# A change to a kernel

A Trainium2 kernel in raw Bass. Each change is traced through the code before it is run; then its result is given, and at the end why.

## The inputs

From the reference program:

~~~python
kernel_name = 'mk_gnn_ffn_d2_gnn_r8_9b8a14'
~~~

The reference program's inputs, by name, type and shape:

~~~text
x: float32 [1250, 512]
src: int32 [40000]
dst: int32 [40000]
L0_gnn_Ws_self: float32 [3, 512, 512]
L0_gnn_Ws_neigh: float32 [3, 512, 512]
L0_gnn_bs: float32 [3, 512]
L0_ffn_gate_w: float32 [16, 512]
L0_ffn_expert_bias: float32 [16]
L0_ffn_shared_gate_up: float32 [1024, 512]
L0_ffn_shared_down: float32 [512, 512]
L0_ffn_expert_gate_up: float32 [16, 1024, 512]
L0_ffn_expert_down: float32 [16, 512, 512]
L1_gnn_norm1_g: float32 [512]
L1_gnn_norm1_b: float32 [512]
L1_gnn_norm2_g: float32 [512]
L1_gnn_norm2_b: float32 [512]
L1_gnn_W_conv: float32 [512, 512]
L1_gnn_b_conv: float32 [512]
L1_gnn_Wq: float32 [512, 512]
L1_gnn_Wk: float32 [512, 512]
L1_gnn_Wv: float32 [512, 512]
L1_gnn_Wo: float32 [512, 512]
L1_gnn_proj: float32 [256, 64]
L1_ffn_input_patterns: float32 [256, 512]
L1_ffn_process_input_weights: float32 [1024, 256]
L1_ffn_process_values: float32 [1024, 256]
L1_ffn_output_input_weights: float32 [256, 256]
L1_ffn_output_patterns: float32 [256, 512]
~~~

## The kernel

This version passes the check below. Parts that the changes do not touch are left out, as marked.

~~~python
from contextlib import ExitStack
import concourse.bass as bass
import concourse.mybir as mybir
F32 = mybir.dt.float32
BF16 = mybir.dt.bfloat16
FP16 = mybir.dt.float16
I32 = mybir.dt.int32
U32 = mybir.dt.uint32
ALU = mybir.AluOpType
ACT = mybir.ActivationFunctionType
AX = mybir.AxisListType
N_TOK, D = 1250, 512
TP = 125
NT = N_TOK // TP
KD = D // 128
# ... lines 16 to 19 left out
RUNS = ECH // RUN
WIN = 40
KEYS = NT * WIN
PASSES = -(-N_TOK // WIN)
# ... lines 24 to 28 left out
NORM_EPS = 1e-5
# ... lines 30 to 37 stand in the diff
K_EPS = 1e-6
# ... lines 39 to 46 left out
    def up(self):
        self.n += 1
        return 1
def build(nc, a):
    with ExitStack() as ctx:
        def sb(name, shape, dt=F32):
            return ctx.enter_context(nc.sbuf_tensor("sb_" + name, shape, dt))[:]
        def sem(name):
            return ctx.enter_context(nc.semaphore(name))
# ... lines 56 to 59 left out
        adj_halves = a_reg[0:TP].bitcast(BF16).rearrange("p (s n h) -> p s n h", s=NT, h=2)
# ... lines 61 to 72 stand in the diff
        inv_deg = sb("inv_deg", [TP, NT])
# ... lines 74 to 92 left out
        slot_i = sb("slot_i", [TP, TOP_K, NT], I32)
        list_i = sb("list_i", [TP, NT, TOP_K], I32)
        tok_id = sb("tok_id", [TP, NT], I32)
# ... lines 96 to 111 stand in the diff
        dst_i = z_reg[0:TP, ECH:2 * ECH].bitcast(I32)
        tile_i = z_reg[0:TP, 2 * ECH:3 * ECH].bitcast(I32)
# ... lines 114 to 125 left out
        first_dst, base = (w_conv_flat[0:TP, 1600 + n * RUNS:1600 + (n + 1) * RUNS] for n in range(2))
# ... lines 127 to 137 left out
        self_sum = blk[0:TP, 1536:2560].rearrange("p (l d) -> p l d", d=D)
        gnn_parts = z_hi_mid + [htok_flat[:, 5 * D:].bitcast(BF16).rearrange("p (t n) -> p t n", n=D)]
# ... lines 140 to 148 stand in the diff
            return v.rearrange("p (t n) -> p t n", t=NT)
        aff, score, hot, prod = (by_tile(small(n)) for n in (0, 1, 2, 3))
        ones_hot = [by_tile(small(4 + k)) for k in range(TOP_K)]
        exp_iota, rank = by_tile(small(7)), by_tile(small(8))
        top8 = small(9)[:, 0:8 * NT].rearrange("p (t n) -> p t n", t=NT)
        top8_i = small(10)[:, 0:8 * NT].bitcast(U32).rearrange("p (t n) -> p t n", t=NT)
        top8_f = small(11)[:, 0:8 * NT].rearrange("p (t n) -> p t n", t=NT)
# ... lines 156 to 165 stand in the diff
        hid = blk[:, 1024:1536]
# ... lines 167 to 179 stand in the diff
        rows3 = blk[0:TP, 0:1536].rearrange("p (m d) -> p m d", d=D)
        attn = blk[:, 1536:2560].rearrange("p (t d) -> p t d", d=D)
# ... lines 182 to 235 left out
        bad_i = blk[0:1, 400:400 + NT].bitcast(I32)
# ... lines 237 to 244 stand in the diff
        list_zeroed, outs_filled, list_scattered = (sem(n) for n in ("list_zeroed", "outs_filled", "list_scattered"))
        ld_take = [sem(f"ld_take{r}") for r in range(NT)]
        out_stored = sem("out_stored")
        v_own, s_own, g_own = (sem(n) for n in ("vector_own", "scalar_own", "pool_own"))
# ... lines 249 to 255 left out
        deg_mm, deg_in, deg_turned, self_in, bias_added = (
            sem(n) for n in ("deg_mm", "deg_in", "deg_turned", "self_in", "bias_added"))
        ln_moments, ln_std, ln_out = (sem(n) for n in ("ln_moments", "ln_std", "ln_out"))
        turned, hT_in = sem("turned"), sem("hT_in")
        z_mm, z_hi, z_diff, z_mid, z_lo = (sem(n) for n in ("z_mm", "z_hi", "z_diff", "z_mid", "z_lo"))
# ... lines 261 to 278 stand in the diff
        DIAG_MM, KM_MM, KMAX_TURNED, K_BIAS_MM = 1, 9, 10, 11
        MEAN_W, HALF, V_ONES, DIAG, KM_READ, K_MAX8, K_DIAG, K_BIAS = 1, 4, 5, 6, 14, 15, 17, 19
        head_pe, head_vec, head_act = (sem("head_" + n) for n in ("pe", "vec", "act"))
# ... lines 282 to 340 left out
        v, s_, g_ = Count(), Count(), Count()
# ... lines 342 to 347 left out
        def turn_of(e, turn):
            return e.bass.s_assert_within(
                turn, 0, PASSES - 1,
                skip_runtime_bounds_check_because="there are PASSES turns at most")
        def run_of(e, run):
# ... lines 353 to 362 stand in the diff
            e.dma_start(x_res[0:112], x_dram[0:112]).then_inc(ld_x, 16)
            e.dma_start(x_res[112:TP], x_dram[112:TP]).then_inc(ld_x, 16)
            e.dma_start(blk[0:TP, 0:N_GNN * D], a["L0_gnn_bs"].partition_broadcast(TP)).then_inc(ld_w0, 16)
            e.dma_start(w_flat[:, 0:2 * KD * D], a["w_gnn"][:, 0:2 * KD * D]).then_inc(ld_w0, 16)
            e.dma_start(w_flat[:, 2 * KD * D:], a["w_gnn"][:, 2 * KD * D:]).then_inc(ld_w1, 16)
# ... lines 368 to 414 stand in the diff
            e.dma_start(n1[:, 0, :], a["L1_gnn_norm1_g"]).then_inc(ld_norms, 16)
# ... lines 416 to 431 left out
        def pool_take(e, i):
            for k in range(TOP_K):
                n = i * TOP_K + k
                r = n % NT
                if n >= NT:
                    e.wait_ge(take_added, n - NT + 1)
# ... lines 438 to 449 stand in the diff
            e.affine_select(out=ident, in_=ident, compare_op=ALU.not_equal, fill=1.0, base=0, pattern=[[-1, 128]],
                            channel_multiplier=1).then_inc(edge_pool, 1)
            e.iota(neg_iota, [[-1, TP]], base=0, channel_multiplier=0,
                   allow_small_or_imprecise_dtypes=True).then_inc(edge_pool, 1)
            e.iota(key_iota, [[1, KEYS]], base=0, channel_multiplier=0,
                   allow_small_or_imprecise_dtypes=True).then_inc(edge_pool, 1)
            e.iota(win_iota, [[WIN, PASSES - 1]], base=WIN, channel_multiplier=0,
                   allow_small_or_imprecise_dtypes=True).then_inc(edge_pool, 1)
# ... lines 458 to 466 left out
            e.wait_ge(node_sum, 3 * NT)
# ... lines 468 to 475 stand in the diff
            e.wait_ge(route_pool, TOK_IOTAS)
# ... lines 477 to 482 left out
            e.wait_ge(list_scattered, 16 * NT * TOP_K)
# ... lines 484 to 498 stand in the diff
                pool_take(e, i)
# ... lines 500 to 510 left out
            e.iota(iota16, [[1, 16]], base=0, channel_multiplier=0,
                   allow_small_or_imprecise_dtypes=True).then_inc(iota_ready, 1)
# ... lines 513 to 515 left out
        def act_silu(e, n):
# ... lines 517 to 520 left out
            e.activation(sil[:, n % 2, 0:w], psum[:, 2 + 2 * (n % 3), 0:w], ACT.Silu).then_inc(sil_ready, 1)
# ... lines 522 to 527 stand in the diff
                e.mul(qk[n // 2][:, 2 * (n % 2):2 * (n % 2) + 2, :].rearrange("p f n -> p (f n)"),
# ... lines 529 to 553 left out
        def scalar(e):
# ... lines 555 to 601 left out
                            act_std(e, 1, i)
# ... lines 603 to 610 stand in the diff
                e.copy(logits_t[:, o:o + w], psum[0:N_EXP, c % 2, 0:w]).then_inc(route_act, 1)
            e.wait_ge(route_pe, LOGITS_TURNED)
            e.activation(aff, psum[0:TP, 1, 0:NT * N_EXP].rearrange("p (t n) -> p t n", t=NT),
# ... lines 614 to 637 stand in the diff
# ... lines 638 to 640 left out
            e.wait_ge(experts_over, 1)
# ... lines 642 to 769 left out
        def vec_hidden(e, n):
            o, w, f = shared_steps[n]
            e.wait_ge(sil_ready, n + 1)
# ... lines 773 to 778 stand in the diff
                r = n % NT
                e.wait_ge(ld_take[r], 16 * (n // NT + 1))
                e.wait_ge(take_added, n)
                e.scalar_tensor_tensor(x_res[:, i, :], ring[:, r, :], gating[:, i, k:k + 1], x_res[:, i, :],
                                       ALU.mult, ALU.add).then_inc(take_added, 1)
# ... lines 784 to 887 left out
        def vector(e):
# ... lines 889 to 1071 left out
            e.tensor_tensor(picked, hot, ones_hot[2], ALU.add).then_inc(route_vec, 1)
# ... lines 1073 to 1093 stand in the diff
            e.wait_ge(route_vec, RANK_READ)
            for k in range(TOP_K):
                e.tensor_tensor(prod, ones_hot[k], rank, ALU.mult).then_inc(v_own, v.up())
                e.wait_ge(v_own, v.n)
                e.tensor_reduce(slot_f[:, :, k], prod, AX.X, ALU.add).then_inc(v_own, v.up())
# ... lines 1099 to 1129 stand in the diff
                    vec_normed(e, 2, i, htok[:, i, :])
# ... lines 1131 to 1284 left out
        def pe_shared_up(e, n):
            o, w, f = shared_steps[n]
            bg = 2 + 2 * (n % 3)
            w_gu, _ = expert_views(0)
# ... lines 1289 to 1296 left out
        def pe_turn_rows(e, g):
            e.wait_ge(s_row, g * 16 + 16)
            for k in range(KD):
                ins = e.transpose(psum[:, 0, k * 128:(k + 1) * 128], xg[:, k * 128:(k + 1) * 128], ident)
            ins.then_inc(s_xt, 1)
        def pe_turn_hidden(e, g, h):
            e.wait_ge(s_hid, g * 2 + h + 3)
            if h == 0:
                e.wait_ge(s_he, g * 2 + 2)
            for k in range(2):
# ... lines 1307 to 1314 stand in the diff
                for part in range(2):
                    if h == 1 and part == 1:
                        pe_turn_hidden(e, g, 0)
                    c = part * D_FF + h * HF
# ... lines 1319 to 1325 stand in the diff
                    pe_turn_hidden(e, g, 1)
                    pe_turn_rows(e, g + 1)
                if k % 2 == 0:
# ... lines 1329 to 1334 stand in the diff
                ins = e.matmul(psum[:, b, s * 256:(s + 1) * 256], qk[n][rows, h // 2, s * 128:(s + 1) * 128],
# ... lines 1336 to 1365 left out
        def tensor(e):
# ... lines 1367 to 1462 left out
            for i in range(NT):
# ... lines 1464 to 1470 stand in the diff
            e.wait_ge(route_pool, BEFORE)
# ... lines 1472 to 1475 left out
            group(e, psum[:, 0, 256:256 + N_EXP], [(ones_b, picked[:, j, :]) for j in range(NT)]).then_inc(route_pe, 1)
# ... lines 1477 to 1500 stand in the diff
                    e.wait_ge(hT_in, 4 * NT + DENSE_TILES)
                    e.wait_ge(ld_qkv, 16)
# ... lines 1503 to 1633 left out
        block = ctx.enter_context(nc.Block())
# ... lines 1635 to 1682 left out
~~~

## The check

Each version is built for the chip and then run in the instruction-level simulator with its race detector on. The run must end, and the outputs must be finite and agree with the reference within bounds. A version can fail by a data race, a semaphore race, a deadlock, NaN or inf, wrong values, a read of memory that it has not written, or a refusal by the build. The simulator fills memory that was never written with NaN and refuses most reads of bytes that still belong to an earlier tile.

## Change 1, to the kernel above

~~~diff
--- before.py
+++ after.py
@@ -30,8 +30,14 @@
 N_EXP, TOP_K, D_FF = 16, 3, 512
 HF = D_FF // 2
 SLOTS = 128
-MIN_BLOCKS = -(-N_TOK * TOP_K // SLOTS)
-MAX_BLOCKS = (N_TOK * TOP_K + N_EXP * SLOTS) // SLOTS
+UNIT = 32
+PER_BLOCK = SLOTS // UNIT
+MAX_UNITS = (N_TOK * TOP_K + N_EXP * (UNIT - 1)) // UNIT
+DUMMY = MAX_UNITS
+UNITS = MAX_UNITS + PER_BLOCK
+N_SLOTS = UNITS * UNIT
+FILL_FROM = N_SLOTS - 5 * SLOTS
+N_TURNS = N_EXP + 2
 W_UP = KD * 2 * D_FF
 HEADS, DH, M_FEAT, N_DENSE = 8, 64, 256, 256
 DENSE_TILES = -(-N_DENSE // TP)
@@ -61,12 +67,13 @@
         adj_lo, adj_hi = adj_halves[:, :, :, 0], adj_halves[:, :, :, 1]
         htok = sb("htok", [TP, NT, D])
         htok_flat = htok.rearrange("p t n -> p (t n)")
-        hT = sb("hT", [128, KD, N_TOK])
+        hT_conv = sb("hT_conv", [128, KD * N_TOK + KD * D])
+        hT = hT_conv[:, 0:KD * N_TOK].rearrange("p (k n) -> p k n", k=KD)
+        w_conv = hT_conv[:, KD * N_TOK:].rearrange("p (k n) -> p k n", k=KD)
         z_reg = sb("z_reg", [128, NT * D])
         z_hi_mid = [part.rearrange("p (t n) -> p t n", n=D)
                     for part in (z_reg[0:TP, 0:NT * D // 2].bitcast(BF16), z_reg[0:TP, NT * D // 2:].bitcast(BF16))]
         w_reg = sb("w_reg", [128, 2, 6 * 1024])
-        w_conv = sb("w_conv", [128, KD, D])
         w_conv_flat = w_conv.rearrange("p k n -> p (k n)")
         blk = sb("blk", [128, 3584])
         ident = sb("ident", [128, 128])
@@ -96,16 +103,16 @@
         picked = sb("picked", [TP, NT, N_EXP], BF16)
         before = sb("before", [TP, TP], BF16)
         ones_b = sb("ones_b", [TP, 128], BF16)
-        n_blk_i = sb("n_blk_i", [128, N_EXP + 1], I32)
-        n_blk_f = sb("n_blk_f", [128, N_EXP])
+        n_unit_i = sb("n_unit_i", [128, N_EXP], I32)
+        n_unit_f = sb("n_unit_f", [128, N_EXP])
         base_f = sb("base_f", [128, N_EXP])
         one16 = sb("one16", [128, N_EXP])
         sil = sb("sil", [128, 2, 418])
         n1 = sb("n1", [128, 2, KD])
         psum = ctx.enter_context(nc.psum_tensor("psum", [128, 8, 512], F32))
         rows_dram = nc.dram_tensor("rows", [N_TOK, D], F32).ap()
-        list_dram = nc.dram_tensor("slot_tokens", [MAX_BLOCKS * SLOTS, 1], I32).ap()
-        outs_dram = nc.dram_tensor("slot_outs", [MAX_BLOCKS * SLOTS, D], F32).ap()
+        list_dram = nc.dram_tensor("slot_tokens", [N_SLOTS, 1], I32).ap()
+        outs_dram = nc.dram_tensor("slot_outs", [N_SLOTS, D], F32).ap()
         x_dram = a["x"].rearrange("(t p) d -> p t d", p=TP)
         o_dram = a["out"].rearrange("(t p) d -> t p d", p=TP)
         src_i = z_reg[0:TP, 0:ECH].bitcast(I32)
@@ -140,9 +147,8 @@
         gnn_diff = htok[:, 3:5, :]
         normed = w_conv_flat[0:TP].rearrange("p (r n) -> p r n", r=4)
         rt = blk[0:TP, 16:16 + 2400]
-        zero_list = blk[:, 2600:2600 + MAX_BLOCKS].bitcast(I32)
+        zero_list = blk[:, 2600:2600 + N_SLOTS // 128].bitcast(I32)
         zero_rows = blk[:, 2660:3172]
-        SPARE = MAX_BLOCKS - MIN_BLOCKS
         def small(n, w=N_EXP * NT):
             return rt[:, n * w:(n + 1) * w]
         def by_tile(v):
@@ -156,10 +162,29 @@
         sel_aff = small(12)[:, 0:TOP_K * NT].rearrange("p (t n) -> p t n", t=NT)
         denom = small(12)[:, 40:40 + NT]
         slot_f = small(13)[:, 0:TOP_K * NT].rearrange("p (t n) -> p t n", t=NT)
-        blk_i = small(14)[:, 0:TOP_K * NT].bitcast(I32).rearrange("p (t n) -> p t n", t=NT)
-        blk_f = small(14)[:, 40:40 + TOP_K * NT].rearrange("p (t n) -> p t n", t=NT)
+        unit_i = small(14)[:, 0:TOP_K * NT].bitcast(I32).rearrange("p (t n) -> p t n", t=NT)
+        unit_f = small(14)[:, 40:40 + TOP_K * NT].rearrange("p (t n) -> p t n", t=NT)
         logits_t = htok_flat[0:N_EXP, 0:N_TOK]
         hid_s = z_reg[:, 0:KD * N_TOK].rearrange("p (k n) -> p k n", k=KD)
+        work = htok_flat[0:1, 1536:]
+        vals = work[:, 0:4 * N_EXP].rearrange("p (v n) -> p v n", v=4)
+        NUMBER, WHOLE, REST, FIRST = range(4)
+        kinds = work[:, 64:96].rearrange("p (a n) -> p a n", a=2)
+        kind_scan = work[:, 96:128].rearrange("p (a n) -> p a n", a=2)
+        places = work[:, 128:160].rearrange("p (a n) -> p a n", a=2)
+        at_turn = work[:, 160:160 + 2 * N_TURNS * N_EXP].rearrange("p (t n) -> p t n", n=N_EXP)
+        turn_vals = work[:, 736:736 + 8 * N_TURNS * N_EXP].rearrange("p (t v n) -> p t v n", v=4, n=N_EXP)
+        turn_iota = work[:, 3040:3040 + N_TURNS]
+        whole_i = work[:, 3060:3076].bitcast(I32)
+        pairs_i = work[:, 3076:3077].bitcast(I32)
+        in_pairs, blocks_in, blocks_to, to_need = (work[:, 3080 + n * N_TURNS:3080 + (n + 1) * N_TURNS] for n in range(4))
+        T_A, T_B = 0, N_TURNS
+        T_VALUE, T_BLOCK, T_NEED, T_PAIRS, T_TURNS, T_END = (
+            2 * N_TURNS, 8 * N_TURNS, 9 * N_TURNS, 10 * N_TURNS, 10 * N_TURNS + 1, 10 * N_TURNS + 2)
+        TAB = T_END + 1
+        tab_f = work[:, 3200:3200 + TAB]
+        turns_f = tab_f[:, 0:8 * N_TURNS].rearrange("p (v t) -> p v t", v=4)
+        tab_i = blk[0:1, 3230:3230 + TAB].bitcast(I32)
         shared_steps = [(o, w, f) for o, w in TOK_CHUNKS for f in range(KD)]
         xg = blk[:, 0:512]
         xgT = blk[:, 512:1024].rearrange("p (k n) -> p k n", k=KD)
@@ -167,13 +192,16 @@
         hidT = blk[:, 1536:2048].rearrange("p (k n) -> p k n", k=KD)
         silg = blk[:, 2048:2560].rearrange("p (h n) -> p h n", h=2)
         y_blk = blk[:, 2560:3072]
-        idx_all = blk[:, 3072:3072 + MAX_BLOCKS].bitcast(I32)
-        idx = blk[:, 3172:3173].bitcast(I32)
+        idx_all = blk[:, 3072:3072 + DUMMY + 1].bitcast(I32)
+        idx = blk[:, 3220:3221].bitcast(I32)
+        LAST_SLOT = 2
+        a_slots = (1, 0)
+        def expert_slot(slot):
+            return w_reg[:, slot, :] if slot < LAST_SLOT else hT_conv[:, 0:6 * 1024]
         def expert_views(slot):
-            w = w_reg[:, slot, :]
+            w = expert_slot(slot)
             return (w[:, 0:W_UP].rearrange("p (k n) -> p k n", k=KD),
                     w[:, W_UP:].rearrange("p (k n) -> p k n", k=KD))
-        slot_need = {x: 16 * (x // 2 + 1 + x % 2) for x in range(N_EXP)}
         ring = z_reg[0:TP, :].rearrange("p (r n) -> p r n", n=D)
         w_q, w_k, w_v = (w_reg[:, 1, n * 2048:(n + 1) * 2048].rearrange("p (k n) -> p k n", k=KD) for n in range(3))
         w_o = w_reg[:, 0, 0:2048].rearrange("p (k n) -> p k n", k=KD)
@@ -237,8 +265,9 @@
         ones_col = blk[0:TP, 420:421]
         top_s = blk[0:TP, 424:432]
         ld_edges, ld_x, ld_w0, ld_w1, ld_router = (sem("ld_" + n) for n in ("edges", "x", "w0", "w1", "router"))
-        ld_up = [sem(f"ld_slot{n}_up") for n in range(2)]
-        ld_down = [sem(f"ld_slot{n}_down") for n in range(2)]
+        ld_shared_up, ld_shared_down = (sem("ld_shared_" + n) for n in ("up", "down"))
+        ld_up = [sem(f"ld_slot{n}_up") for n in range(3)]
+        ld_down = [sem(f"ld_slot{n}_down") for n in range(3)]
         ld_wconv, ld_qkv, ld_wo, ld_norms, ld_last, ld_values = (
             sem("ld_" + n) for n in ("wconv", "qkv", "wo", "norms", "last", "values"))
         rows_stored = [sem(f"rows_stored{n}") for n in range(4)]
@@ -261,18 +290,18 @@
         self_mm, neigh_mm, self_added, node_sum, x_gnn = (
             sem(n) for n in ("self_mm", "neigh_mm", "self_added", "node_sum", "x_gnn"))
         route_pool, route_pe, route_act, route_vec = (sem("route_" + n) for n in ("pool", "pe", "act", "vec"))
-        TOK_IOTAS, BEFORE = 2, 4
+        TOK_IOTAS, TURN_IOTA, BEFORE = 2, 3, 5
         LOGITS_TURNED, RANKS = 4, 5
         AFF = 4
-        FILLS, ONES, PICKED, N_BLK, RANK_READ, SLOT, LIST = 2, 4, 5, 6, 7, 10, 11
+        FILLS, ONES, PICKED, RANK_READ, SLOT, LIST, TABLE = 2, 4, 5, 6, 9, 10, 11
         gate_mm, up_mm, sil_ready, hid_s_ready, down_mm, x_shared = (
             sem(n) for n in ("gate_mm", "up_mm", "sil_ready", "hid_s_ready", "down_mm", "x_shared"))
         s_pass, s_idx, s_col, s_row, s_out = (
             sem(n) for n in ("gather_may_go", "idx_in", "idx_column", "rows_in", "block_out"))
         s_xt, s_xe, s_gu, s_sil, s_hid, s_ht, s_he, s_dn, s_y = (sem(n) for n in (
             "x_turned", "x_copied", "gate_up", "silu", "hidden", "hid_turned", "hid_copied", "down", "block_y"))
-        s_exp, stored, experts_over, take_added = (
-            sem(n) for n in ("expert_done", "blocks_stored", "experts_over", "take_added"))
+        slot_free, stored, experts_over, take_added = (
+            sem(n) for n in ("slot_free", "blocks_stored", "experts_over", "take_added"))
         qkv_mm, qk_in, v_in, sq_ready = (sem(n) for n in ("qkv_mm", "qk_in", "v_in", "sq_ready"))
         prep_pe, prep_vec, bn_var, bn_std, xn_ready = (
             sem(n) for n in ("prep_pe", "prep_vec", "bn_var", "bn_std", "xn_ready"))
@@ -353,10 +382,32 @@
             return e.bass.s_assert_within(
                 run, 0, RUNS - 1,
                 skip_runtime_bounds_check_because="the loop ends before RUNS")
-        def block_of(e, g):
+        def unit_of(e, u):
             return e.bass.s_assert_within(
-                g, 0, MAX_BLOCKS - 1,
-                skip_runtime_bounds_check_because="the experts' blocks are at most MAX_BLOCKS in all")
+                u, 0, DUMMY,
+                skip_runtime_bounds_check_because="the experts' units are at most MAX_UNITS in all, and the dummy's")
+        def from_table(e, column, turn, low, high):
+            return e.value_load(tab_i[0:1, bass.ds(turn + column, 1)], min_val=low, max_val=high)
+        def number_of(e, kind, turn):
+            return from_table(e, T_VALUE * NUMBER + kind, turn, 0, N_EXP - 1)
+        def whole_of(e, turn):
+            return from_table(e, T_VALUE * WHOLE + T_A, turn, 1, N_TOK // SLOTS)
+        def rest_of(e, kind, turn):
+            return from_table(e, T_VALUE * REST + kind, turn, 1, PER_BLOCK)
+        def first_of(e, kind, turn):
+            return from_table(e, T_VALUE * FIRST + kind, turn, 0, DUMMY)
+        def block_at(e, turn):
+            return from_table(e, T_BLOCK, turn, 0, N_SLOTS // UNIT + 2 * N_TURNS)
+        def pairs_of(e):
+            return e.value_load(tab_i[0:1, T_PAIRS:T_PAIRS + 1], min_val=1, max_val=N_EXP // 2)
+        def turns_of(e):
+            return (e.value_load(tab_i[0:1, T_TURNS:T_TURNS + 1], min_val=2, max_val=N_EXP),
+                    e.value_load(tab_i[0:1, T_END:T_END + 1], min_val=3, max_val=N_TURNS - 1))
+        def sync_weights(e, x, slot):
+            w = expert_slot(slot)
+            one = a["w_expert"][bass.ds(x, 1)].rearrange("o p n -> (o p) n")
+            e.dma_start(w[:, 0:W_UP], one[:, 0:W_UP]).then_inc(ld_up[slot], 16)
+            e.dma_start(w[:, W_UP:], one[:, W_UP:]).then_inc(ld_down[slot], 16)
         def sync(e):
             e.dma_start(src_i, a["src"]).then_inc(ld_edges, 16)
             e.dma_start(dst_i, a["dst"]).then_inc(ld_edges, 16)
@@ -368,47 +419,40 @@
             e.dma_start(gate_w.rearrange("p k n -> p (k n)"), a["L0_ffn_gate_w"]).then_inc(ld_router, 16)
             e.dma_start(bias16, a["L0_ffn_expert_bias"].partition_broadcast(TP)).then_inc(ld_router, 16)
             e.wait_ge(z_lo, 3 * NT)
-            e.dma_start(w_reg[:, 0, 0:W_UP], a["w_shared"][:, 0:W_UP]).then_inc(ld_up[0], 16)
-            e.dma_start(w_reg[:, 0, W_UP:], a["w_shared"][:, W_UP:]).then_inc(ld_down[0], 16)
+            e.dma_start(w_reg[:, 0, 0:W_UP], a["w_shared"][:, 0:W_UP]).then_inc(ld_shared_up, 16)
+            e.dma_start(w_reg[:, 0, W_UP:], a["w_shared"][:, W_UP:]).then_inc(ld_shared_down, 16)
             for i in range(NT):
                 e.wait_ge(ln_out, NT + i + 1)
                 e.dma_start(rows_dram[tile(i), :], normed[:, i % 4, :]).then_inc(rows_stored[i % 4], 16)
-            e.wait_ge(self_mm, 3 * NT)
-            e.dma_start(w_reg[:, 1, 0:W_UP], a["w_expert"][0][:, 0:W_UP]).then_inc(ld_up[1], 16)
-            e.dma_start(w_reg[:, 1, W_UP:], a["w_expert"][0][:, W_UP:]).then_inc(ld_down[1], 16)
             for n in range(4):
                 e.wait_ge(rows_stored[n], 16 * len(range(n, NT, 4)))
             e.wait_ge(turned, 4 * NT)
-            e.dma_start(w_conv_flat, a["L1_gnn_W_conv"]).then_inc(ld_wconv, 16)
-            e.wait_ge(route_vec, N_BLK)
+            e.wait_ge(route_vec, TABLE)
             e.wait_ge(outs_filled, 16)
             e.sem_inc(s_xt, 1)
             e.sem_inc(s_hid, 2)
             e.sem_inc(s_he, 2)
             e.sem_inc(s_y, 1)
             e.sem_inc(s_out, 16)
-            e.wait_ge(down_mm, NT)
-            done = 0
-            for x in range(N_EXP):
-                if x + 1 < N_EXP:
-                    if x >= 1:
-                        e.wait_ge(s_exp, x)
-                    e.dma_start(w_reg[:, x % 2, 0:W_UP], a["w_expert"][x + 1][:, 0:W_UP]).then_inc(ld_up[x % 2], 16)
-                    e.dma_start(w_reg[:, x % 2, W_UP:], a["w_expert"][x + 1][:, W_UP:]).then_inc(ld_down[x % 2], 16)
-                else:
-                    e.wait_ge(s_exp, x)
-                    e.dma_start(w_reg[:, 1, :], a["w_qkv"]).then_inc(ld_qkv, 16)
-                number = e.value_load(n_blk_i[0:1, x:x + 1], min_val=1, max_val=10)
-                with e.Fori(0, number) as i:
-                    block = done + i
-                    e.wait_ge(s_y, block + 2)
-                    e.dma_start(outs_dram[bass.ds(block_of(e, block) * SLOTS, SLOTS), :], y_blk).then_inc(s_out, 16)
-                done = e.snap(done + number)
-            e.wait_ge(s_out, done * 16 + 16)
-            e.sem_inc(stored, 1)
+            pairs = pairs_of(e)
+            with e.Fori(0, pairs) as pair:
+                for j in range(2):
+                    for kind, slot in ((T_A, a_slots[j]), (T_B, LAST_SLOT)):
+                        x = number_of(e, kind, pair * 2 + j)
+                        free = 2 * j + (2 if kind == T_B else 1)
+                        e.wait_ge(slot_free, pair * 4 + free)
+                        sync_weights(e, x, slot)
+            turns, end = turns_of(e)
+            with e.Fori(turns, end) as turn:
+                x = number_of(e, T_B, turn)
+                free = from_table(e, T_NEED, turn, 4, 3 * N_TURNS)
+                e.wait_ge(slot_free, free)
+                sync_weights(e, x, LAST_SLOT)
+            e.dma_start(w_reg[:, 1, :], a["w_qkv"]).then_inc(ld_qkv, 16)
             e.wait_ge(take_added, TOP_K * DENSE_TILES)
             e.wait_ge(experts_over, 1)
             e.dma_start(w_reg[:, 0, 0:KD * D], a["w_last"][:, 0:KD * D]).then_inc(ld_wo, 16)
+            e.dma_start(w_conv_flat, a["L1_gnn_W_conv"]).then_inc(ld_wconv, 16)
             e.wait_ge(take_added, TOP_K * NT)
             for n, name in enumerate(("L1_gnn_b_conv", "L1_gnn_norm2_g", "L1_gnn_norm2_b")):
                 e.dma_start(rows3[:, n, :], a[name].partition_broadcast(TP)).then_inc(ld_norms, 16)
@@ -438,12 +482,16 @@
                 e.indirect_dma_start(
                     ring[:, r, :], None, outs_dram,
                     bass.IndirectOffsetOnAxis(ap=slot_i[:, k, i:i + 1], axis=0)).then_inc(ld_take[r], 16)
-        def pool_gather(e, g, column):
-            e.tensor_copy(idx, column).then_inc(s_col, 1)
+        def pool_gather(e, g, unit, rows):
+            e.tensor_copy(idx, idx_all[:, bass.ds(unit_of(e, unit), 1)]).then_inc(s_col, 1)
             e.wait_ge(s_col, g + 1)
             e.sem_inc(s_pass, 1)
-            e.indirect_dma_start(xg, None, rows_dram,
-                                 bass.IndirectOffsetOnAxis(ap=idx, axis=0)).then_inc(s_row, 16)
+            e.indirect_dma_start(xg[0:rows], None, rows_dram,
+                                 bass.IndirectOffsetOnAxis(ap=idx[0:rows], axis=0)).then_inc(s_row, 16)
+        def pool_rest(e, kind, turn, g, unit):
+            with e.Fori(0, rest_of(e, kind, turn)) as i:
+                e.wait_ge(s_xt, g + i + 1)
+                pool_gather(e, g + i, unit + i, UNIT)
         def gpsimd(e):
             e.memset(ident, 0.0).then_inc(edge_pool, 1)
             e.wait_ge(edge_pool, 1)
@@ -468,8 +516,10 @@
             e.iota(exp_iota, [[0, NT], [1, N_EXP]], base=0, channel_multiplier=0,
                    allow_small_or_imprecise_dtypes=True).then_inc(route_pool, 1)
             e.iota(tok_id, [[TP, NT]], base=0, channel_multiplier=1).then_inc(route_pool, 1)
+            e.iota(turn_iota, [[1, N_TURNS]], base=1, channel_multiplier=0,
+                   allow_small_or_imprecise_dtypes=True).then_inc(route_pool, 1)
             e.memset(before, 1.0).then_inc(route_pool, 1)
-            e.wait_ge(route_pool, 3)
+            e.wait_ge(route_pool, BEFORE - 1)
             e.affine_select(out=before, in_=before, compare_op=ALU.is_gt, fill=0.0, base=0, pattern=[[1, TP]],
                             channel_multiplier=-1).then_inc(route_pool, 1)
             e.wait_ge(route_vec, LIST)
@@ -484,15 +534,30 @@
             for n in range(4):
                 e.wait_ge(rows_stored[n], 16 * len(range(n, NT, 4)))
             e.wait_ge(outs_filled, 16)
-            total = e.value_load(n_blk_i[0:1, N_EXP:N_EXP + 1], min_val=N_EXP, max_val=MAX_BLOCKS)
-            e.dma_start(idx_all, list_dram.rearrange("(p c) o -> p (c o)", p=128)).then_inc(s_idx, 16)
-            e.wait_ge(s_idx, 16)
-            with e.Fori(0, total) as g:
-                e.wait_ge(s_xt, g + 1)
-                pool_gather(e, g, idx_all[:, bass.ds(block_of(e, g), 1)])
+            e.wait_ge(route_vec, TABLE)
+            for j in range(PER_BLOCK):
+                e.dma_start(idx_all[j * UNIT:(j + 1) * UNIT, :],
+                            list_dram.rearrange("(p c) o -> p (c o)", p=UNIT)[:, j:j + DUMMY + 1]).then_inc(s_idx, 16)
+            e.memset(xg, 0.0).then_inc(g_own, g_.up())
+            turns, end = turns_of(e)
+            e.wait_ge(g_own, g_.n)
+            e.wait_ge(s_idx, 16 * PER_BLOCK)
+            with e.Fori(0, turns) as turn:
+                g = block_at(e, turn)
+                pool_rest(e, T_B, turn, g, first_of(e, T_B, turn))
+                g = g + rest_of(e, T_B, turn)
+                unit = first_of(e, T_A, turn)
+                whole = whole_of(e, turn)
+                with e.Fori(0, whole) as i:
+                    e.wait_ge(s_xt, g + i + 1)
+                    pool_gather(e, g + i, unit + i * PER_BLOCK, SLOTS)
+                pool_rest(e, T_A, turn, g + whole, unit + whole * PER_BLOCK)
+            with e.Fori(turns, end) as turn:
+                pool_rest(e, T_B, turn, block_at(e, turn), first_of(e, T_B, turn))
+            total = block_at(e, end)
             e.wait_ge(s_xt, total + 1)
             e.sem_inc(s_pass, 1)
-            pool_gather(e, total, idx_all[:, 0:1])
+            pool_gather(e, total, DUMMY, UNIT)
             e.wait_ge(stored, 1)
             e.wait_ge(down_mm, NT)
             for i in range(NT):
@@ -522,6 +587,29 @@
         def act_copy_rows(e, g):
             e.wait_ge(s_xt, g + 2)
             e.copy(xgT.rearrange("p k n -> p (k n)"), psum[:, 0, :]).then_inc(s_xe, 1)
+        def act_block(e, g, unit):
+            for h in range(2):
+                e.wait_ge(s_gu, g * 2 + h + 1)
+                e.activation(silg[:, h, :], psum[:, 1 + h, 0:HF], ACT.Silu).then_inc(s_sil, 1)
+            act_copy_rows(e, g + 1)
+            e.wait_ge(s_dn, g + 1)
+            e.wait_ge(s_out, g * 16 + 16)
+            e.copy(y_blk, psum[:, 5, :]).then_inc(s_y, 1)
+            e.wait_ge(s_y, g + 2)
+            e.dma_start(outs_dram[bass.ds(unit_of(e, unit) * UNIT, SLOTS), :], y_blk).then_inc(s_out, 16)
+        def act_unit(e, g, unit):
+            e.wait_ge(s_gu, g * 2 + 2)
+            e.activation(silg[:, 0, 0:128], psum[:, 1, 0:128], ACT.Silu).then_inc(s_sil, 2)
+            act_copy_rows(e, g + 1)
+            e.wait_ge(s_dn, g + 1)
+            e.wait_ge(s_out, g * 16 + 16)
+            e.copy(y_blk[:, 0:128], psum[:, 5, 0:128]).then_inc(s_y, 1)
+            e.wait_ge(s_y, g + 2)
+            e.dma_start(outs_dram[bass.ds(unit_of(e, unit) * UNIT, UNIT), :].rearrange("t (c n) -> c t n", c=KD),
+                        y_blk[:, 0:128]).then_inc(s_out, 16)
+        def act_rest(e, kind, turn, g, unit):
+            with e.Fori(0, rest_of(e, kind, turn)) as i:
+                act_unit(e, g + i, unit + i)
         def act_projected(e, n):
             if n < 4:
                 e.wait_ge(qkv_mm, n + 1)
@@ -603,8 +691,8 @@
             e.wait_ge(route_vec, 1)
             e.dma_start(list_dram.rearrange("(p c) o -> p (c o)", p=128), zero_list).then_inc(list_zeroed, 16)
             e.wait_ge(route_vec, 2)
-            e.dma_start(outs_dram[MIN_BLOCKS * SLOTS:, :].rearrange("(b p) d -> p b d", p=SLOTS),
-                        zero_rows.unsqueeze(1).to_broadcast([128, SPARE, D])).then_inc(outs_filled, 16)
+            e.dma_start(outs_dram[FILL_FROM:, :].rearrange("(b p) d -> p b d", p=SLOTS),
+                        zero_rows.unsqueeze(1).to_broadcast([128, (N_SLOTS - FILL_FROM) // SLOTS, D])).then_inc(outs_filled, 16)
             e.wait_ge(x_gnn, NT)
             for c, (o, w) in enumerate(TOK_CHUNKS):
                 e.wait_ge(route_pe, c + 1)
@@ -614,24 +702,26 @@
                          ACT.Sigmoid).then_inc(route_act, 1)
             for n in range(len(shared_steps)):
                 act_silu(e, n)
-            e.wait_ge(route_vec, N_BLK)
+            e.wait_ge(route_vec, TABLE)
             e.wait_ge(down_mm, NT)
             e.wait_ge(x_shared, NT)
             e.wait_ge(outs_filled, 16)
             act_copy_rows(e, 0)
-            done = 0
-            for x in range(N_EXP):
-                number = e.value_load(n_blk_i[0:1, x:x + 1], min_val=1, max_val=10)
-                with e.Fori(0, number) as i:
-                    block = done + i
-                    for h in range(2):
-                        e.wait_ge(s_gu, block * 2 + h + 1)
-                        e.activation(silg[:, h, :], psum[:, 1 + h, 0:HF], ACT.Silu).then_inc(s_sil, 1)
-                    act_copy_rows(e, block + 1)
-                    e.wait_ge(s_dn, block + 1)
-                    e.wait_ge(s_out, block * 16 + 16)
-                    e.copy(y_blk, psum[:, 5, :]).then_inc(s_y, 1)
-                done = e.snap(done + number)
+            turns, end = turns_of(e)
+            with e.Fori(0, turns) as turn:
+                g = block_at(e, turn)
+                act_rest(e, T_B, turn, g, first_of(e, T_B, turn))
+                g = g + rest_of(e, T_B, turn)
+                unit = first_of(e, T_A, turn)
+                whole = whole_of(e, turn)
+                with e.Fori(0, whole) as i:
+                    act_block(e, g + i, unit + i * PER_BLOCK)
+                act_rest(e, T_A, turn, g + whole, unit + whole * PER_BLOCK)
+            with e.Fori(turns, end) as turn:
+                act_rest(e, T_B, turn, block_at(e, turn), first_of(e, T_B, turn))
+            total = block_at(e, end)
+            e.wait_ge(s_out, total * 16 + 16)
+            e.sem_inc(stored, 1)
             for t in range(DENSE_TILES + 4):
                 for i in of_tiles(t, 4, 0, DENSE_TILES):
                     e.wait_ge(turned, 4 * NT + i + 1)
@@ -773,6 +863,82 @@
             e.wait_ge(up_mm, n + 1)
             e.tensor_tensor(hid_s[:, f, o:o + w], sil[:, n % 2, 0:w], psum[:, 3 + 2 * (n % 3), 0:w],
                             ALU.mult).then_inc(hid_s_ready, 1)
+        def vec_turn_values(e):
+            e.tensor_scalar(kinds[:, 0, :], vals[:, WHOLE, :], 1.0, None, ALU.is_ge).then_inc(v_own, v.up())
+            e.scalar_tensor_tensor(vals[:, REST, :], vals[:, WHOLE, :], -float(PER_BLOCK), n_unit_f[0:1], ALU.mult,
+                                   ALU.add).then_inc(v_own, v.up())
+            e.tensor_copy(vals[:, NUMBER, :], exp_iota[0:1, 0, :]).then_inc(v_own, v.up())
+            e.wait_ge(v_own, v.n)
+            e.scalar_tensor_tensor(kinds[:, 1, :], n_unit_f[0:1], 1.0, kinds[:, 0, :], ALU.is_ge,
+                                   ALU.subtract).then_inc(v_own, v.up())
+            e.tensor_tensor_scan(kind_scan[:, 0, :], one16[0:1], kinds[:, 0, :], 0.0, ALU.mult,
+                                 ALU.add).then_inc(v_own, v.up())
+            e.wait_ge(v_own, v.n)
+            e.tensor_tensor_scan(kind_scan[:, 1, :], one16[0:1], kinds[:, 1, :], 0.0, ALU.mult,
+                                 ALU.add).then_inc(v_own, v.up())
+            e.wait_ge(v_own, v.n)
+            e.tensor_tensor(places, kinds, kind_scan, ALU.mult).then_inc(v_own, v.up())
+            e.wait_ge(v_own, v.n)
+            e.wait_ge(route_pool, TURN_IOTA)
+            for n in range(2):
+                e.tensor_tensor(at_turn[:, n * N_TURNS:(n + 1) * N_TURNS, :],
+                                places[:, n:n + 1, :].to_broadcast([1, N_TURNS, N_EXP]),
+                                turn_iota.unsqueeze(2).to_broadcast([1, N_TURNS, N_EXP]),
+                                ALU.is_equal).then_inc(v_own, v.up())
+            e.wait_ge(v_own, v.n)
+            for n in range(4):
+                e.tensor_tensor(turn_vals[:, :, n, :], at_turn, vals[:, n:n + 1, :].to_broadcast([1, 2 * N_TURNS, N_EXP]),
+                                ALU.mult).then_inc(v_own, v.up())
+        def vec_table(e):
+            e.wait_ge(v_own, v.n)
+            e.tensor_reduce(turns_f.rearrange("p v t -> p t v"), turn_vals, AX.X, ALU.add).then_inc(v_own, v.up())
+            e.tensor_scalar(pairs_i, kind_scan[:, 0, N_EXP - 1:], 1.0, None, ALU.add).then_inc(v_own, v.up())
+            e.wait_ge(v_own, v.n)
+            e.tensor_scalar(turns_f[:, WHOLE:REST + 1, :], turns_f[:, WHOLE:REST + 1, :], 1.0, None,
+                            ALU.max).then_inc(v_own, v.up())
+            e.tensor_scalar(turns_f[:, FIRST, :], turns_f[:, FIRST, :], float(DUMMY), None, ALU.add).then_inc(v_own, v.up())
+            e.tensor_single_scalar(pairs_i, pairs_i, 1, ALU.arith_shift_right).then_inc(v_own, v.up())
+            e.wait_ge(v_own, v.n)
+            e.tensor_copy(tab_f[:, T_PAIRS:T_PAIRS + 1], pairs_i).then_inc(v_own, v.up())
+            e.tensor_tensor(blocks_in, turns_f[:, WHOLE, T_A:T_A + N_TURNS], turns_f[:, REST, T_A:T_A + N_TURNS],
+                            ALU.add).then_inc(v_own, v.up())
+            e.wait_ge(v_own, v.n)
+            two = tab_f[:, T_TURNS:T_TURNS + 1]
+            e.tensor_scalar(two, tab_f[:, T_PAIRS:T_PAIRS + 1], 2.0, None, ALU.mult).then_inc(v_own, v.up())
+            e.wait_ge(v_own, v.n)
+            e.scalar_tensor_tensor(tab_f[:, T_END:T_END + 1], two, 1.0, kind_scan[:, 1, N_EXP - 1:], ALU.add,
+                                   ALU.max).then_inc(v_own, v.up())
+            e.tensor_scalar(in_pairs, turn_iota, two, None, ALU.is_le).then_inc(v_own, v.up())
+            e.tensor_scalar(to_need, turn_iota, two, 2.0, ALU.add, ALU.add).then_inc(v_own, v.up())
+            e.wait_ge(v_own, v.n)
+            e.tensor_tensor(blocks_in, blocks_in, in_pairs, ALU.mult).then_inc(v_own, v.up())
+            e.scalar_tensor_tensor(tab_f[:, T_NEED:T_NEED + N_TURNS], turn_iota, 2.0, to_need, ALU.mult,
+                                   ALU.min).then_inc(v_own, v.up())
+            e.wait_ge(v_own, v.n)
+            e.tensor_tensor(blocks_in, blocks_in, turns_f[:, REST, T_B:T_B + N_TURNS], ALU.add).then_inc(v_own, v.up())
+            e.memset(in_pairs, 1.0).then_inc(v_own, v.up())
+            e.wait_ge(v_own, v.n)
+            e.tensor_tensor_scan(blocks_to, in_pairs, blocks_in, 0.0, ALU.mult, ALU.add).then_inc(v_own, v.up())
+            e.wait_ge(v_own, v.n)
+            e.tensor_tensor(tab_f[:, T_BLOCK:T_BLOCK + N_TURNS], blocks_to, blocks_in, ALU.subtract).then_inc(v_own, v.up())
+            e.wait_ge(v_own, v.n)
+            e.tensor_copy(tab_i, tab_f).then_inc(route_vec, 1)
+        def vec_block(e, g):
+            for h in range(2):
+                e.wait_ge(s_sil, g * 2 + h + 1)
+                e.tensor_tensor(hid[:, h * HF:(h + 1) * HF], silg[:, h, :], psum[:, 1 + h, HF:2 * HF],
+                                ALU.mult).then_inc(s_hid, 1)
+                e.wait_ge(s_ht, g * 2 + h + 1)
+                e.tensor_copy(hidT[:, 2 * h:2 * h + 2, :].rearrange("p k n -> p (k n)"),
+                              psum[:, 3 + h, 0:256]).then_inc(s_he, 1)
+        def vec_unit(e, g):
+            e.wait_ge(s_sil, g * 2 + 2)
+            e.tensor_tensor(hid[:, 0:128], silg[:, 0, 0:128], psum[:, 1, 128:256], ALU.mult).then_inc(s_hid, 2)
+            e.wait_ge(s_ht, g * 2 + 2)
+            e.tensor_copy(hidT[:, 0, :], psum[:, 3, 0:128]).then_inc(s_he, 2)
+        def vec_rest(e, kind, turn, g):
+            with e.Fori(0, rest_of(e, kind, turn)) as i:
+                vec_unit(e, g + i)
         def vec_take(e, i):
             for k in range(TOP_K):
                 n = i * TOP_K + k
@@ -1073,21 +1239,24 @@
             for n in range(3):
                 vec_hidden(e, n)
             e.wait_ge(route_pe, RANKS)
-            e.tensor_scalar(n_blk_i[:, 0:N_EXP], psum[:, 0, 256:256 + N_EXP], float(SLOTS - 1), float(SLOTS),
-                            ALU.add, ALU.max).then_inc(v_own, v.up())
-            e.wait_ge(v_own, v.n)
-            e.tensor_single_scalar(n_blk_i[:, 0:N_EXP], n_blk_i[:, 0:N_EXP], SLOTS.bit_length() - 1,
+            e.tensor_scalar(n_unit_i, psum[:, 0, 256:256 + N_EXP], float(UNIT - 1), None, ALU.add).then_inc(v_own, v.up())
+            e.tensor_scalar(whole_i, psum[0:1, 0, 256:256 + N_EXP], -1.0, 0.0, ALU.add, ALU.max).then_inc(v_own, v.up())
+            e.wait_ge(v_own, v.n)
+            e.tensor_single_scalar(n_unit_i, n_unit_i, UNIT.bit_length() - 1,
                                    ALU.arith_shift_right).then_inc(v_own, v.up())
-            e.wait_ge(v_own, v.n)
-            e.tensor_copy(n_blk_f, n_blk_i[:, 0:N_EXP]).then_inc(v_own, v.up())
-            e.wait_ge(v_own, v.n)
-            e.tensor_tensor_scan(base_f, one16, n_blk_f, 0.0, ALU.mult, ALU.add).then_inc(v_own, v.up())
-            e.wait_ge(v_own, v.n)
-            e.tensor_copy(n_blk_i[:, N_EXP:N_EXP + 1], base_f[:, N_EXP - 1:N_EXP]).then_inc(route_vec, 1)
-            e.wait_ge(route_vec, N_BLK)
-            e.tensor_tensor(base_f, base_f, n_blk_f, ALU.subtract).then_inc(v_own, v.up())
-            e.wait_ge(v_own, v.n)
-            e.tensor_scalar(base_f, base_f, float(SLOTS), None, ALU.mult).then_inc(v_own, v.up())
+            e.tensor_single_scalar(whole_i, whole_i, SLOTS.bit_length() - 1,
+                                   ALU.arith_shift_right).then_inc(v_own, v.up())
+            e.wait_ge(v_own, v.n)
+            e.tensor_copy(n_unit_f, n_unit_i).then_inc(v_own, v.up())
+            e.tensor_copy(vals[:, WHOLE, :], whole_i).then_inc(v_own, v.up())
+            e.wait_ge(v_own, v.n)
+            e.tensor_tensor_scan(base_f, one16, n_unit_f, 0.0, ALU.mult, ALU.add).then_inc(v_own, v.up())
+            e.wait_ge(v_own, v.n)
+            e.tensor_tensor(base_f, base_f, n_unit_f, ALU.subtract).then_inc(v_own, v.up())
+            e.wait_ge(v_own, v.n)
+            e.tensor_scalar(vals[:, FIRST, :], base_f[0:1], -float(DUMMY), None, ALU.add).then_inc(v_own, v.up())
+            e.wait_ge(v_own, v.n)
+            e.tensor_scalar(base_f, base_f, float(UNIT), None, ALU.mult).then_inc(v_own, v.up())
             e.wait_ge(v_own, v.n)
             e.tensor_tensor(rank, psum[0:TP, 0, 0:NT * N_EXP].rearrange("p (t n) -> p t n", t=NT),
                             base_f[0:TP].unsqueeze(1).to_broadcast([TP, NT, N_EXP]), ALU.add).then_inc(route_vec, 1)
@@ -1099,31 +1268,33 @@
                 e.wait_ge(v_own, v.n)
                 e.tensor_copy(slot_i[:, k, :], slot_f[:, :, k]).then_inc(route_vec, 1)
             e.wait_ge(route_vec, SLOT)
-            e.tensor_single_scalar(blk_i, slot_i.rearrange("p k t -> p t k"), SLOTS.bit_length() - 1,
+            e.tensor_single_scalar(unit_i, slot_i.rearrange("p k t -> p t k"), UNIT.bit_length() - 1,
                                    ALU.arith_shift_right).then_inc(v_own, v.up())
             e.wait_ge(v_own, v.n)
-            e.tensor_scalar(blk_f, blk_i, -float(SLOTS * MAX_BLOCKS - 1), None, ALU.mult).then_inc(v_own, v.up())
-            e.wait_ge(v_own, v.n)
-            e.scalar_tensor_tensor(list_i, slot_f, float(MAX_BLOCKS), blk_f, ALU.mult, ALU.add).then_inc(route_vec, 1)
-            for n in range(3, len(shared_steps)):
+            e.tensor_scalar(unit_f, unit_i, -float(N_SLOTS - 1), None, ALU.mult).then_inc(v_own, v.up())
+            e.wait_ge(v_own, v.n)
+            e.scalar_tensor_tensor(list_i, slot_f, float(UNITS), unit_f, ALU.mult, ALU.add).then_inc(route_vec, 1)
+            vec_hidden(e, 3)
+            vec_turn_values(e)
+            vec_hidden(e, 4)
+            vec_table(e)
+            for n in range(5, len(shared_steps)):
                 vec_hidden(e, n)
             for i in range(NT):
                 e.wait_ge(down_mm, i + 1)
                 e.tensor_tensor(x_res[:, i, :], x_res[:, i, :], psum[0:TP, 2 + i % 6, :], ALU.add).then_inc(x_shared, 1)
             e.wait_ge(down_mm, NT)
-            done = 0
-            for x in range(N_EXP):
-                number = e.value_load(n_blk_i[0:1, x:x + 1], min_val=1, max_val=10)
-                with e.Fori(0, number) as i:
-                    block = done + i
-                    for h in range(2):
-                        e.wait_ge(s_sil, block * 2 + h + 1)
-                        e.tensor_tensor(hid[:, h * HF:(h + 1) * HF], silg[:, h, :], psum[:, 1 + h, HF:2 * HF],
-                                        ALU.mult).then_inc(s_hid, 1)
-                        e.wait_ge(s_ht, block * 2 + h + 1)
-                        e.tensor_copy(hidT[:, 2 * h:2 * h + 2, :].rearrange("p k n -> p (k n)"),
-                                      psum[:, 3 + h, 0:256]).then_inc(s_he, 1)
-                done = e.snap(done + number)
+            turns, end = turns_of(e)
+            with e.Fori(0, turns) as turn:
+                g = block_at(e, turn)
+                vec_rest(e, T_B, turn, g)
+                g = g + rest_of(e, T_B, turn)
+                whole = whole_of(e, turn)
+                with e.Fori(0, whole) as i:
+                    vec_block(e, g + i)
+                vec_rest(e, T_A, turn, g + whole)
+            with e.Fori(turns, end) as turn:
+                vec_rest(e, T_B, turn, block_at(e, turn))
             e.wait_ge(x_shared, NT)
             for t in range(DENSE_TILES + 3):
                 for i in of_tiles(t, 3, 0, DENSE_TILES):
@@ -1307,8 +1478,9 @@
                 ins = e.transpose(psum[:, 3 + h, k * 128:(k + 1) * 128],
                                   hid[:, h * HF + k * 128:h * HF + (k + 1) * 128], ident)
             ins.then_inc(s_ht, 1)
-        def pe_block(e, x, g):
-            w_gu, w_dn = expert_views((x + 1) % 2)
+        def pe_block(e, slot, landing, g):
+            w_gu, w_dn = expert_views(slot)
+            e.wait_ge(ld_up[slot], landing)
             e.wait_ge(s_xe, g + 1)
             e.wait_ge(s_hid, g * 2 + 2)
             for h in range(2):
@@ -1319,7 +1491,7 @@
                     ins = group(e, psum[:, 1 + h, part * HF:(part + 1) * HF],
                                 [(xgT[:, k, :], w_gu[:, k, c:c + HF]) for k in range(KD)])
                 ins.then_inc(s_gu, 1)
-            e.wait_ge(ld_down[(x + 1) % 2], slot_need[x])
+            e.wait_ge(ld_down[slot], landing)
             e.wait_ge(s_y, g + 1)
             for k in range(KD):
                 if k == 2:
@@ -1329,6 +1501,35 @@
                     e.wait_ge(s_he, g * 2 + k // 2 + 3)
                 ins = e.matmul(psum[:, 5, :], hidT[:, k, :], w_dn[:, k, :], start=(k == 0), stop=(k == KD - 1))
             ins.then_inc(s_dn, 1)
+        def pe_unit(e, slot, landing, g):
+            w_gu, w_dn = expert_views(slot)
+            e.wait_ge(ld_up[slot], landing)
+            e.wait_ge(s_xe, g + 1)
+            e.wait_ge(s_hid, g * 2 + 2)
+            for k in range(KD):
+                both = w_gu[:, k, :].rearrange("p (u n) -> p u n", u=2)
+                for c in range(PER_BLOCK):
+                    ins = e.matmul(psum[c * UNIT:(c + 1) * UNIT, 1, 0:256].rearrange("p (u n) -> p u n", u=2),
+                                   xgT[:, k, 0:UNIT], both[:, :, c * 128:(c + 1) * 128], start=(k == 0),
+                                   stop=(k == KD - 1))
+            ins.then_inc(s_gu, 2)
+            pe_turn_rows(e, g + 1)
+            e.wait_ge(s_he, g * 2 + 2)
+            e.wait_ge(s_hid, g * 2 + 4)
+            e.transpose(psum[:, 3, 0:128], hid[:, 0:128], ident).then_inc(s_ht, 2)
+            e.wait_ge(ld_down[slot], landing)
+            e.wait_ge(s_y, g + 1)
+            e.wait_ge(s_he, g * 2 + 4)
+            for k in range(KD):
+                for c in range(PER_BLOCK):
+                    ins = e.matmul(psum[c * UNIT:(c + 1) * UNIT, 5, 0:128], hidT[:, 0, k * UNIT:(k + 1) * UNIT],
+                                   w_dn[:, k, c * 128:(c + 1) * 128], start=(k == 0), stop=(k == KD - 1))
+            ins.then_inc(s_dn, 1)
+        def pe_rest(e, kind, turn, slot, landing, g):
+            with e.Fori(0, rest_of(e, kind, turn)) as i:
+                pe_unit(e, slot, landing, g + i)
+        def pe_slot_free(e):
+            e.matmul(psum[0:1, 6, 0:2], ident[:, 0:1], ident[:, 0:2], start=True, stop=True).then_inc(slot_free, 1)
         def pe_features(e, n, h, b):
             rows = slice(64 * (h % 2), 64 * (h % 2) + 64)
             for s in range(2):
@@ -1464,7 +1665,8 @@
                 ins = e.transpose(psum[0:TP, 1, i * N_EXP:(i + 1) * N_EXP], logits_t[:, tile(i)],
                                   ident[0:N_EXP, 0:N_EXP])
             ins.then_inc(route_pe, 1)
-            e.wait_ge(ld_up[0], 16)
+            pe_slot_free(e)
+            e.wait_ge(ld_shared_up, 16)
             for n in range(3):
                 pe_shared_up(e, n)
             e.wait_ge(route_vec, PICKED)
@@ -1477,24 +1679,35 @@
             for n in range(3, len(shared_steps)):
                 pe_shared_up(e, n)
             e.wait_ge(hid_s_ready, len(shared_steps))
-            e.wait_ge(ld_down[0], 16)
+            pe_slot_free(e)
+            e.wait_ge(ld_shared_down, 16)
             _, w_dn = expert_views(0)
             for i in range(NT):
                 if i >= 6:
                     e.wait_ge(x_shared, i - 5)
                 group(e, psum[0:TP, 2 + i % 6, :], [(hid_s[:, k, tile(i)], w_dn[:, k, :])
                                                     for k in range(KD)]).then_inc(down_mm, 1)
-            e.wait_ge(route_vec, RANK_READ)
+            e.wait_ge(route_vec, TABLE)
             e.wait_ge(x_shared, NT)
+            pe_slot_free(e)
             pe_turn_rows(e, 0)
-            done = 0
-            for x in range(N_EXP):
-                e.wait_ge(ld_up[(x + 1) % 2], slot_need[x])
-                number = e.value_load(n_blk_i[0:1, x:x + 1], min_val=1, max_val=10)
-                with e.Fori(0, number) as i:
-                    pe_block(e, x, done + i)
-                done = e.snap(done + number)
-                e.matmul(psum[0:1, 6, 0:2], ident[:, 0:1], ident[:, 0:2], start=True, stop=True).then_inc(s_exp, 1)
+            pairs = pairs_of(e)
+            turns, end = turns_of(e)
+            with e.Fori(0, pairs) as pair:
+                for j in range(2):
+                    turn = pair * 2 + j
+                    g = block_at(e, turn)
+                    pe_rest(e, T_B, turn, LAST_SLOT, turn * 16 + 16, g)
+                    pe_slot_free(e)
+                    g = g + rest_of(e, T_B, turn)
+                    whole = whole_of(e, turn)
+                    with e.Fori(0, whole) as i:
+                        pe_block(e, a_slots[j], pair * 16 + 16, g + i)
+                    pe_rest(e, T_A, turn, a_slots[j], pair * 16 + 16, g + whole)
+                    pe_slot_free(e)
+            with e.Fori(turns, end) as turn:
+                pe_rest(e, T_B, turn, LAST_SLOT, turn * 16 + 16, block_at(e, turn))
+                pe_slot_free(e)
             e.matmul(psum[0:1, 6, 0:2], ident[:, 0:1], ident[:, 0:2], start=True, stop=True).then_inc(experts_over, 1)
             for i in range(NT):
                 if i == DENSE_TILES:
~~~

### Trace

1. The diff in order, without judgement.
 - Constants: blocks of 128 slots become units of 32. The shape `N_SLOTS`, the fill start and `N_TURNS` = 18 are new.
 - `hT` and `w_conv` merge into `hT_conv`, whose first 6144 columns become expert slot 2.
 - `n_unit_i`, the DRAM list and the outs are resized.
 - Scratch `work` lies in `htok_flat[0:1, 1536:]`, `tab_i` in `blk` 3230:3413, `idx` at 3220.
 - Semaphores: `ld_shared_*`, three `ld_up`/`ld_down`, `slot_free`, `TURN_IOTA`, `TABLE`.
 - sync: weight loads by table; `w_conv` and `w_qkv` loads move.
 - Pool: `turn_iota`, `xg` memset, gathers of 32 or 128 rows.
 - ACT: `act_block`, `act_unit`, output DMAs, `stored`.
 - Vector: table computation, `vec_block`, `vec_unit`.
 - PE: `pe_unit` on banks 1, 3, 5; `pe_slot_free` on bank 6.

2. Sizes. `MAX_UNITS` = (3750 + 496)//32 = 132, `DUMMY` = 132, `UNITS` = 136, `N_SLOTS` = 4352, `FILL_FROM` = 3712. At least 3750 slots are used, so rows below 3712 are all written by experts. For slot 32u+q, `list_i` gives 136(32u+q) - 4351u = 136q + u, which is row q, column u of the `p=32` view. The four index loads shift by j, ending at column 3+133 = 136. They fit.

3. Scratch. `at_turn` ends at 736, `turn_vals` at 3040, `turn_iota` at 3058, `whole_i` at 3076, the four rows at 3152, `tab_f` at 3383 of 3584. `logits_t` stops at 1250. `tab_i` lies past `zero_rows` (ends 3172), `idx_all` (3205) and `idx`. Every `tab_f` column is written: 0:144 by `turns_f`, then block, need, pairs, turns, end. SBUF growth is nil.

4. Table waits. `route_pool` counts exp_iota 1, tok_id 2, turn_iota 3, before 4, select 5; these match `TURN_IOTA` and `BEFORE`. `route_vec` reaches 6 at rank, 9 at slots, 10 at list, 11 at table. Dependent vector ops have `e.wait_ge(v_own, v.n)` between them; the memset of `in_pairs` comes after the waited multiply.

5. Can a weight load overwrite a slot in use? `slot_free` is 1 after logits, 2 after shared up, 3 after shared down, then 4 and 5 in turn 0, 6 and 7 in turn 1. Loads of pair 0 wait 1 (slot 1), 2 (slot 2, over `hT`), 3 (slot 0), 4 (slot 2). Pair 1 waits 5, 6, 7, 8. Turn 1's B needs turn 0's B done, count 4. The tail at t = two needs 2·two+2, and `T_NEED` = min(2·two+2, 2·two+3) agrees; t = two+2 gives 2·two+5, also right. The Trainium skill (TensorE) states that matmuls complete in program order, so the small matmul's increment covers earlier reads.

6. Is `w_qkv` into slot 1 early? `T_END` is at least two+1, so one tail load runs and waits 2·two+2. Slot 1's last A ends at 2·two+1. Closed. `w_conv` follows `experts_over`.

7. Does `pe_slot_free` collide in bank 6? The first follows logits that need `x_gnn`, the second `hid_s_ready`, the third `x_shared` NT. Readers of bank 6 have finished.

8. `pe_unit` handshakes. At g it waits `s_xe` g+1 and `s_hid` 2g+2, so bank 1 is read out. `s_gu`, `s_sil`, `s_hid`, `s_ht`, `s_he` each advance two, keeping the block formulas valid. Bank 3 is rewritten after `s_he` 2g+2; bank 5 after `s_y` g+1. `xgT` is overwritten after `s_xt` g+3, behind the matmuls. The four column tiles start at partitions 0, 32, 64, 96, legal positions, and `first_mm` clears bits per quadrant, so the interleaved k groups keep their sums (the Trainium skill, PSUM). Transposing `hid` puts chunk c in columns 32c:32c+32, as the down matmul reads.

9. Rows 32:128 of `xg` when a unit gathers 32: zero from the memset or older rows, hence written. The memset follows `TABLE`, after which routing scratch is finished, and `g_own` is waited before gathering. `y_blk` is rewritten only after `s_out` 16g+16, and its DMA waits `s_y` g+2. The output DMA pairs [4,32,128] with [128,128], equal in elements and in order; the printed lines do not settle whether the builder compares shapes.

10. What happens in a dummy A turn? If the number of experts with more than 128 tokens is odd, `pairs` rounds up. That turn has WHOLE = max(0,1) = 1, REST = 1, FIRST = 0+132. The whole block uses units 132..135, inside. Then `act_rest(e, T_A, turn, g + whole, unit + whole * PER_BLOCK)` gives unit 136. Outs rows would be 4352:4384 of 4352, and the gather reads `idx_all` column 136 of 133, `blk` 3208, which no printed line writes. The assertion has its runtime check skipped. This is a real hole, conditional on parity.

11. Is parity odd on the drawn input? Mean load is 3750/16 = 234. If every expert exceeds 128, A = 16, pairs = 8, and there is no dummy A. The tail B dummy uses unit 132 and one unit only, which fits. With fewer large experts, A may be 15 or 14. The loads depend on inputs that are left out.

12. Counts at the end. `block_at(end)` equals all blocks; ACT waits `s_out` 16·total+16 and increments `stored`. PE has already issued `pe_turn_rows(total)`, served by the dummy gather, and ACT copied it. No cycle appears.

13. Weighing: handshakes, slot reuse and table arithmetic close. The riskiest new access is slot 2 over `hT`, closed by `e.wait_ge(slot_free, pair * 4 + free)` with free = 2. The single open fault is the out-of-bounds dummy A rest, met only with an odd number of large experts. The forecast leans to a pass; otherwise an access out of bounds is expected.

Verdict before the run: it passes the check (chance of passing: 66 in 100).

### Result

The version passed the check.

## Why change 1 passed

A near version produced NaN or inf:

~~~text
NonfiniteError: psum has 1536 nan elements, 2.34375%
~~~

From that version to this one:

~~~diff
--- before.py
+++ after.py
@@ -539,5 +539,7 @@
                 e.dma_start(idx_all[j * UNIT:(j + 1) * UNIT, :],
                             list_dram.rearrange("(p c) o -> p (c o)", p=UNIT)[:, j:j + DUMMY + 1]).then_inc(s_idx, 16)
+            e.memset(xg, 0.0).then_inc(g_own, g_.up())
             turns, end = turns_of(e)
+            e.wait_ge(g_own, g_.n)
             e.wait_ge(s_idx, 16 * PER_BLOCK)
             with e.Fori(0, turns) as turn:
@@ -555,4 +557,5 @@
             total = block_at(e, end)
             e.wait_ge(s_xt, total + 1)
+            e.sem_inc(s_pass, 1)
             pool_gather(e, total, DUMMY, UNIT)
             e.wait_ge(stored, 1)
~~~

Every turn opens with `pool_rest(e, T_B, ...)`, whose gather fills only `xg[0:rows]` with rows = 32. `pe_turn_rows` still transposes all 128 partitions of `xg`, so partitions 32 to 127 need bytes from elsewhere. `e.memset(xg, 0.0)` supplies them, and `e.wait_ge(g_own, g_.n)` holds the first gather until the zeros have landed.

The near version lacks both lines. The routing scratch and other printed earlier users of these columns of `blk` cover `0:TP`, so partitions 0 to 124 held old values, and likely 125 to 127 were never written. That gives 3 rows × 512 columns = 1536 elements, and 1536 of 128 × 512 = 65536 is 2.34375%, the message's figures. The transpose puts them in bank 0 as columns 125 to 127 of four 128-column groups.

The deciding rule, that never-written memory is NaN and NaN on the way fails, comes from the check and the message. `pe_unit` reads only `xgT[:, k, 0:UNIT]`, and a whole block gathers all 128 rows. On a chip the leftovers would likely be dropped; not run. For the other differing line, `e.sem_inc(s_pass, 1)`, the printed lines show no waiter; the NaN count is explained without it.

The trace in hindsight. The forecast was right. Step 9 decided it: "Rows 32:128 of `xg` when a unit gathers 32: zero from the memset or older rows, hence written", with `g_own` waited before gathering. It did not single out partitions 125 to 127, and step 13 named slot 2 over `hT` as riskiest instead. Step 10's hole stands in the passing version: with an odd number of experts above 128 tokens, the dummy turn reaches unit 136 against `DUMMY` = 132 and rows 4352:4384 of 4352. The pass suggests, without proof, that the drawn input has an even number; the odd case is not run. The result settles step 9's doubt about the output DMA shapes. Step 7 rested partly on left-out lines, and step 12 left `s_pass` aside.

To carry over. When a gather is narrowed to part of a tile while a later transpose still reads the whole tile, check partition by partition who first wrote the remainder, including partitions above a 125-row scratch.
